# A change to a kernel

A Trainium2 kernel in raw Bass. Each change is traced through the code before it is run; then its result is given, and at the end why.

## The inputs

From the reference program:

~~~python
kernel_name = 'mk_lm_tower_d1_tok_ids512_r4_e95f8c'
~~~

The reference program's inputs, by name, type and shape:

~~~text
x: int32 [32, 512]
L0_tok_byte_emb: float32 [64, 128]
L0_tok_ngram_emb: float32 [6, 25000, 128]
L0_tok_ngram_gates: float32 [6]
L0_tok_W_enc: float32 [128, 256]
L0_tok_b_enc: float32 [128]
L0_attn_WQ: float32 [3, 4, 128, 32]
L0_attn_WK: float32 [3, 4, 128, 32]
L0_attn_WV: float32 [3, 4, 128, 32]
L0_attn_WG: float32 [3, 128, 128]
L0_attn_WO: float32 [3, 128, 128]
L0_attn_gn_w: float32 [3, 128]
L0_attn_gn_b: float32 [3, 128]
L0_attn_ln1_w: float32 [3, 128]
L0_attn_ln1_b: float32 [3, 128]
L0_attn_ln2_w: float32 [3, 128]
L0_attn_ln2_b: float32 [3, 128]
L0_attn_ffn_w1: float32 [3, 128, 512]
L0_attn_ffn_b1: float32 [3, 512]
L0_attn_ffn_w2: float32 [3, 512, 128]
L0_attn_ffn_b2: float32 [3, 128]
L0_ffn_W1: float32 [8, 128, 256]
L0_ffn_b1: float32 [8, 256]
L0_ffn_W2: float32 [8, 256, 128]
L0_ffn_b2: float32 [8, 128]
L0_ffn_Wg: float32 [128, 8]
L0_ffn_bg: float32 [8]
~~~

## The kernel

This version passes the check below. Parts that the changes do not touch are left out, as marked.

~~~python
from contextlib import ExitStack
import numpy as np
import concourse.bass as bass
from concourse import mybir
F32 = mybir.dt.float32
BF16 = mybir.dt.bfloat16
I32 = mybir.dt.int32
U32 = mybir.dt.uint32
ALU = mybir.AluOpType
ACT = mybir.ActivationFunctionType
AX_X = mybir.AxisListType.X
P = 128
S = 512
CH = S // P
H = 128
HEADS = 4
HD = H // HEADS
LAYERS = 3
FFN = 512
FB = FFN // P
VOCAB = 64
GRAMS = (3, 4, 5, 6, 7, 8)
NG = len(GRAMS)
HASHES = 25000
E = 8
EH = 256
EB = EH // P
DONE = 1 << 20
LATER_GATHERS = (7.05, 12.5, 21.34, 22.17, 59.24, 65.47, 86.1, 94.55, 101.98, 104.91, 113.22, 119.36)
LAGS = ((0.13, 11.99), (28.45, 40.29))
EARLY = ((-15.83, 3.58), (12.53, 32.61))
CLOSING = ((2.51, 3.01), (1.38, 3.83))
AT = {
# ... lines 34 to 93 left out
TILE = 512
TC = TILE // P
SETS = 4
EPS = 1e-5
ROW = H + 4
NORMS = 2 * LAYERS
OWN = NORMS - 1
APART = 0.35
WIDE = H + 1
LT_COLS = 4 * H + WIDE + FFN + FB * WIDE
EXPERT_COLS = EH + EB * H + EB + H
def columns(widths):
    at, out = 0, {}
    for name, width in widths:
        out[name] = slice(at, at + width)
        at += width
    return out, at
CONST, CONST_COLS = columns([
    ("cos", CH * 2 * H), ("sin", CH * 2 * H), ("causal", P), ("heads", P), ("eye", P),
    ("before", P), ("gram_scale", NG), ("beyond", 1), ("vocab", 1), ("byte", 1), ("token", CH), ("rank", E),
    ("region", E), ("half", 16), ("tile", 64), ("gram_row", NG),
    ("parity", 2)])
PARAM, PARAM_COLS = columns([
    ("ln1_w", LAYERS), ("ln1_b", LAYERS), ("ln2_w", LAYERS), ("ln2_b", LAYERS), ("gn_w", LAYERS),
    ("gn_b", LAYERS), ("ffn_b1", LAYERS * FB), ("gates", NG), ("bg", E), ("wg", E), ("enc_byte", H),
    ("enc_gram", H), ("byte_emb", VOCAB), ("b_enc", H), ("ffn_b2", LAYERS * WIDE)])
LW, _ = columns([("qk", 2 * H), ("v", H), ("g", H), ("o", WIDE), ("w1", FFN), ("w2", FB * WIDE)])
EW, _ = columns([("w1", EH), ("w2", EB * H), ("b1", EB), ("b2", H)])
def constants(n_tokens):
    c = np.zeros((P, CONST_COLS), np.float32)
    f32 = np.float32
    half = HD // 2
# ... lines 126 to 132 left out
    sign = np.tile([-1.0, 1.0], half)
# ... lines 134 to 150 left out
    c[:, CONST["rank"]] = E - np.arange(E)
    c[:, CONST["region"]] = np.arange(E) * (n_tokens + TILE)
    c[:, CONST["half"]] = -0.5
    c[:, CONST["tile"]] = np.arange(64)
    c[:, CONST["parity"]] = (i[:, None] // HD) % 2 == np.arange(2)[None, :]
    return c
def tower_program(nc, x, gram_table, layer_w, params, consts, expert_w, out):
    n_tokens = out.shape[0]
    batches = n_tokens // S
    pairs = batches // 2
    rows = n_tokens // P
    region = n_tokens + TILE
    tiles = n_tokens // TILE + E - 1
    tiles += -tiles % SETS
    assert tiles + SETS <= 64
    slots = nc.dram_tensor("routed_rows", (E * region + TILE, ROW), F32, kind="Internal").ap()
    with ExitStack() as ctx:
        def sb(name, shape, dt=F32):
            return ctx.enter_context(nc.sbuf_tensor(name, shape, dt))
        def sem(name):
            return ctx.enter_context(nc.semaphore(name))
        def two(make, name, *a):
            return [make(f"{name}{s}", *a) for s in range(2)]
        def halves(name):
            return [[sem(f"{name}{st}_{h}") for h in range(2)] for st in range(2)]
# ... lines 176 to 190 left out
        def const(name):
            return con[:, CONST[name]]
        def param(name, k=None, width=1):
            a = par[:, PARAM[name]]
            return a if k is None else a[:, k * width:(k + 1) * width]
# ... lines 196 to 198 left out
        grams = two(sb, "grams", [P, NG, CH, H])
# ... lines 200 to 203 left out
        X = two(sb, "X", [P, CH, WIDE + 1])
# ... lines 205 to 216 left out
        qk = two(sb, "qk", [P, CH, 2 * H])
        V = two(sb, "V", [P, CH, H])
# ... lines 219 to 222 left out
        qm = two(sb, "qm", [P, 2, HEADS, 2 * P])
# ... lines 224 to 228 left out
        A = [hid[s][:, :, :, :].rearrange("p h (c x) (y q) -> p h c (x y) q", c=2, q=P) for s in range(2)]
        qk2 = [hid[s][:, :, 0:2, :] for s in range(2)]
        squares = two(sb, "squares", [P, CH, WIDE])
# ... lines 232 to 244 left out
        base = sb("base", [P, CH + 1, E])
        def lent(buf, at, shape, dt=F32):
            flat_buf = buf[:, :, :] if len(buf.shape) == 3 else buf[:, :, :, :].rearrange("p a c n -> p (a c) n")
            flat_buf = flat_buf.rearrange("p a n -> p (a n)")
            n = int(np.prod(shape))
            v = flat_buf[:, at:at + n]
            v = v if dt == F32 else v.bitcast(dt)
            return v if len(shape) == 1 else v.rearrange("p (a n) -> p a n", a=shape[0])
        GP = NG * P
# ... lines 254 to 258 left out
        mod_i = [lent(grams[1], n * GP, [NG, P], I32) for n in range(3)]
        quot_i = lent(grams[1], 3 * GP, [NG, P], I32)
        limb_i = lent(qk[0], 0, [NG, P], I32)
        sched = sb("sched", [1, 2, tiles - SETS], I32)
        cnt = sb("cnt", [1, 4, E])
        cnt_i = sb("cnt_i", [1, 2, E], I32)
        cum = sb("cum", [1, E])
        past = lent(squares[0], 0, [tiles - SETS, E])[0:1]
        pastn = lent(squares[1], 0, [tiles - SETS, E])[0:1]
        tiled = sb("tiled", [1, 3, tiles - SETS])
        pad = sb("pad", [P, TC, ROW])
        er = [lent(grams[0], j * TC * ROW, [TC, ROW]) for j in range(SETS)]
        ew = [lent(grams[1], j * EXPERT_COLS, [EXPERT_COLS]) for j in range(SETS)]
        e_id_in = sb("e_id_in", [P, SETS, TC], U32)
        e_id = sb("e_id", [P, SETS, TC], U32)
        exn, exT, ehb, ey = xn + V, xT + zp, sq + [h0[0][0], h0[1][0]], side_n + [h0[0][1], h0[1][1]]
        eh = [hid[j // 2][:, j % 2].rearrange("p (b x) n -> p b (x n)", b=EB) for j in range(SETS)]
        psum = ctx.enter_context(nc.psum_tensor("psum", [P, 8, 512], F32))
        def bank(s, k):
            return psum[:, 4 * s + k, :]
        def chunks(ap):
            return ap.rearrange("p (c n) -> p c n", c=CH)
# ... lines 281 to 317 left out
        sc_p = two(sem, "scores_in_psum")
        sc_s = two(sem, "scores_masked")
        y_p = two(sem, "y_in_psum")
# ... lines 321 to 342 left out
        e_sched = sem("schedule_ready")
        e_pad = two(sem, "regions_padded")
        def each_set(name):
            return [sem(f"{name}{j}") for j in range(SETS)]
        e_in = each_set("tile_and_weights_loaded")
        e_xn = sem("tile_normed")
        e_T = sem("tile_transposed")
        e_xT = sem("tile_transpose_ready")
        e_hp = sem("expert_hidden_in_psum")
        e_hs = sem("expert_hidden_ready")
        e_yp = sem("expert_out_in_psum")
        e_hb = sem("tile_bias_added")
        e_ys = sem("expert_out_ready")
        e_out = each_set("expert_rows_stored")
        block = ctx.enter_context(nc.Block())
        def nth(it, per, k):
            return it * per + (k + 1)
        def wait_apart(eng, signal, value, carrier):
            eng.wait_ge(signal, value)
            eng.sem_inc(carrier, 1)
        ATTEND, FEED = 29.8, 14.4
        FIRST, EMBED, ROUTE = 20, 70.6, 62
        def one_by_one(lag, *parts):
            start = lag
            for part, length in parts:
                for point in part:
                    yield start + point
                start += length
        def by_progress(*streams):
            at = [next(stream) for stream in streams]
            while min(at) < DONE:
                n = at.index(min(at))
                at[n] = next(streams[n], DONE)
        def sequences(s, h, attend, feed):
            for it in range(pairs):
                for l in range(LAYERS):
                    yield attend(it, s, l, h), ATTEND
                    yield feed(it, s, l, h), FEED
        def early(part, after=0):
            for point in part:
                yield after + APART * point
        def beside(s, h, embed, route):
            yield early(embed(0, s, h)), FIRST + ROUTE + LAGS[s][h] - EARLY[s][h]
            for it in range(pairs):
                if it + 1 < pairs:
                    yield embed(it + 1, s, h), EMBED
                    yield route(it, s, h), ROUTE if it + 2 < pairs else ROUTE + EMBED
                else:
                    yield early(route(it, s, h), CLOSING[s][h]), 0
        def main_program(embed, attend, feed, route, *others):
            streams = [(s, h, LAGS[s][h]) for s in range(2) for h in range(2)]
            by_progress(*[one_by_one(lag + FIRST, *sequences(s, h, attend, feed)) for s, h, lag in streams],
                        *[one_by_one(EARLY[s][h], *beside(s, h, embed, route)) for s, h, _ in streams],
                        *[one_by_one(EARLY[s][h], *other(s, h)) for s, h, _ in streams for other in others])
        def at(name, h, l=0):
            return AT[name][h][l]
        def pads_done(group):
            groups = range(group % 2, group + 1, 2)
            blocks = sum(4 if g == 0 else 2 - (2 * g + 3 > n_tokens // TILE) for g in groups)
            return 16 * (E * blocks + (group % 2 == 0))
        def half_chunks(h):
            return range(2 * h, 2 * h + 2)
        CS = [slice(2 * h, 2 * h + 2) for h in range(2)]
        TS = [slice(2 * h * P, (2 * h + 2) * P) for h in range(2)]
        def wide(ap):
            return ap[:, 0:2 * WIDE].rearrange("p (c n) -> p c n", n=WIDE)
        def bank_a(s, h):
            return bank(s, 2 * h)
        def bank_b(s, h):
            return bank(s, 2 * h + 1)
        @block.sync
        def _(sp):
            def padded(row):
                return slots[row:row + TILE, :].rearrange("(p c) w -> p c w", p=P)
            def pad_block(block, group):
                for e in range(E):
                    sp.dma_start(padded(e * region + block * TILE), pad[:, :, :]).then_inc(e_pad[group % 2], 16)
            sp.wait_ge(s_p, 1)
            sp.dma_start(xi[0:rows, 0:P], x[0:batches, :].rearrange("b (q t) -> (b q) t", t=P)).then_inc(s_x, 16)
            sp.dma_start(xi[0:rows - 1, P:P + 7],
                         x[0:batches, :].rearrange("b (q t) -> (b q) t", t=P)[1:rows, 0:7]).then_inc(s_x, 16)
            sp.dma_start(con[:, :], consts).then_inc(s_con, 16)
            sp.dma_start(par[:, :], params).then_inc(s_par, 16)
            sp.dma_start(lw[:, :, :], layer_w.rearrange("l p n -> p l n")).then_inc(s_lw, 16)
            for s in range(2):
                sp.dma_start(xb[s][:, :], x[s:s + 1, :].partition_broadcast(P)).then_inc(x_in[s], 16)
            sp.wait_ge(s_hash_f, 5)
            for block in range(4):
                pad_block(block, 0)
            sp.dma_start(padded(E * region), pad[:, :, :]).then_inc(e_pad[0], 16)
            for it in range(1, pairs):
                if it > 1:
                    sp.wait_ge(e_pad[it % 2], pads_done(it - 2))
                for s in range(2):
                    if 2 * it + 2 + s <= n_tokens // TILE:
                        pad_block(2 * it + 2 + s, it)
                    sp.wait_ge(hot[s], nth(it - 1, 2, 1))
                    sp.dma_start(xb[s][:, :], x[it * 2 + s:it * 2 + s + 1, :].partition_broadcast(P))\
                      .then_inc(x_in[s], 16)
            for s in range(2):
                sp.wait_ge(x_in[s], 16 * pairs)
            def load_rows(off, j):
                sp.dma_start(er[j], slots[off, :].rearrange("(c p) w -> p c w", p=P)).then_inc(e_in[j], 16)
            def load_weights(ex, j):
                sp.dma_start(ew[j], expert_w[ex, :, :].rearrange("a p n -> (a p) n")).then_inc(e_in[j], 16)
            def first(j):
                return slice(j * region, j * region + TILE)
            for h in range(2):
                sp.wait_ge(acc_step[1][h], pairs * NG)
            for j in range(SETS):
                load_weights(slice(j, j + 1), j)
            for h in range(2):
                sp.wait_ge(acc_step[0][h], pairs * NG)
            for s in range(2):
                sp.wait_ge(r_done[s], 16 * CH * pairs)
            for group in (pairs - 2, pairs - 1):
                sp.wait_ge(e_pad[group % 2], pads_done(group))
            for j in range(SETS):
                load_rows(first(j), j)
            for j in range(SETS):
                sp.wait_ge(e_hb, j + 1)
                load_rows(first(SETS + j), j)
                sp.wait_ge(e_yp, j + 1)
                load_weights(slice(SETS + j, SETS + j + 1), j)
            sp.wait_ge(e_sched, 1)
            with sp.Fori(1, tiles // SETS) as it:
                for j in range(SETS):
                    tile = (it - 1) * SETS + j
                    sp.wait_ge(e_hb, nth(it, SETS, j))
                    off = sp.value_load(sched[0:1, 0, bass.ds(tile, 1)], min_val=0, max_val=E * region)
                    ex = sp.value_load(sched[0:1, 1, bass.ds(tile, 1)], min_val=0, max_val=E - 1)
                    load_rows(bass.ds(off, TILE), j)
                    sp.wait_ge(e_yp, nth(it, SETS, j))
                    load_weights(bass.ds(ex, 1), j)
            for j in range(SETS):
                sp.wait_ge(e_in[j], (tiles // SETS + 1) * 32)
        @block.gpsimd
        def _(pool):
            pool.memset(xi[:, :], 0).then_inc(s_p, 1)
# ... lines 482 to 486 left out
            def times(k):
                return mult_i[:, k:k + 1].to_broadcast([P, NG * P])
            def flat(a):
                return a.rearrange("p g n -> p (g n)")
# ... lines 491 to 503 left out
            def link(ins):
                step[0] += 1
                ins.then_inc(s_pool, 1)
                pool.wait_ge(s_pool, step[0])
            def gathered(it, s, h):
                for n in range(2 * NG):
                    yield (1.25 * n - 15, 4.2 * n, LATER_GATHERS[n])[min(it, 2)]
                    if n == 0 and it:
                        pool.wait_ge(acc_step[s][h], it * NG)
                    g, c = n // 2, 2 * h + n % 2
                    at = (it * 2 + s) * CH + c
                    pool.indirect_dma_start(grams[s][:, g, c, :], None, gram_table,
                                            bass.IndirectOffsetOnAxis(ap=idx_all[:, g, at:at + 1], axis=0))\
                        .then_inc(g_done[s][h], 16)
            def gathers(s, h):
                for it in range(pairs):
                    yield gathered(it, s, h), (FIRST + LAGS[s][h] - EARLY[s][h], 72, 3 * (ATTEND + FEED))[min(it, 2)]
            def norm_rstd(it, s, k, h):
                pool.wait_ge(n_ss[s][h], nth(it, OWN, k))
                pool.tensor_tensor(rstd[s][:, CS[h]], ss[s][:, CS[h]], const("half")[:, 0:2], ALU.pow)\
                    .then_inc(n_rstd[s][h], 1)
            def rstd_in_place(ap):
                return pool.tensor_tensor(ap, ap, const("half")[:, 0:2].unsqueeze(2), ALU.pow)
            def embed(it, s, h):
                yield at("pool rstd0", h)
                pool.wait_ge(x0_mom[s], nth(it, 2, h))
                rstd_in_place(side_mom[s][:, CS[h], 1:2]).then_inc(x0_scale[s], 1)
                yield at("pool rstd", h)
                pool.wait_ge(x0_ss[s], nth(it, 2, h))
                pool.tensor_tensor(rstd0[s][:, CS[h]], ss0[s][:, CS[h]], const("half")[:, 0:2], ALU.pow)\
                    .then_inc(x0_r[s], 1)
            def attend(it, s, l, h):
                if l:
                    yield at("pool rstd1", h, l)
                    norm_rstd(it, s, 2 * l - 1, h)
                yield at("pool gr", h, l)
                n = CH * HEADS // 2
                c = slice(h * n, (h + 1) * n)
                pool.wait_ge(y_ms[s], nth(it * LAYERS + l, 2, h))
                pool.tensor_tensor(gr[s][:, c], ms[s][:, c], const("half")[:, 0:n], ALU.pow).then_inc(y_r[s], 1)
            def feed(it, s, l, h):
                yield at("pool rstd2", h, l)
                norm_rstd(it, s, 2 * l, h)
            def route(it, s, h):
                yield at("pool rstd_r", h)
                pool.wait_ge(r_mom[s], nth(it, 2, h))
                rstd_in_place(row[s][:, CS[h], H + 2:H + 3]).then_inc(r_scale[s], 1)
                yield at("pool scatter", h)
                pool.wait_ge(r_slot[s], nth(it, 2, h))
                pool.wait_ge(e_pad[max(it - 1, 0) % 2], pads_done(max(it - 1, 0)))
                for c in half_chunks(h):
                    pool.indirect_dma_start(slots, bass.IndirectOffsetOnAxis(ap=slot[s][:, c:c + 1], axis=0),
                                            row[s][:, c, :], None).then_inc(r_done[s], 16)
            main_program(embed, attend, feed, route, gathers)
            for s in range(2):
                for h in range(2):
                    pool.wait_ge(g_done[s][h], pairs * (16 * NG * 2))
            with pool.Fori(0, tiles // SETS) as it:
                for j in range(SETS):
                    wait_apart(pool, e_ys, nth(it, SETS, j + 2), waits_passed)
                    for c in range(TC):
                        pool.indirect_dma_start(out, bass.IndirectOffsetOnAxis(ap=e_id[:, j, c:c + 1], axis=0),
                                                ey[j][:, c, :], None, bounds_check=n_tokens - 1, oob_is_err=False)\
                            .then_inc(e_out[j], 16)
            for j in range(SETS):
                pool.wait_ge(e_out[j], (tiles // SETS) * (16 * TC))
        @block.scalar
        def _(act):
            act.wait_ge(s_par, 16)
            act.activation(gate[:, :], param("gates"), ACT.Tanh, scale=0.5).then_inc(s_gate_t, 1)
            def embed(it, s, h):
                yield at("act accT", h)
                act.wait_ge(accT_p[s], nth(it, 2, h))
                act.activation(side_T[s][:, TS[h]], bank_b(s, h)[:, 0:2 * P], ACT.Copy).then_inc(accT_s[s], 1)
                yield at("act h0", h)
                act.wait_ge(h0_p[s], nth(it, 2, h))
                act.activation(h0[s][it % 2][:, CS[h], :], chunks(bank_b(s, h))[:, 0:2, :], ACT.Copy).then_inc(h0_s[s], 1)
                yield at("act ss0", h)
                act.wait_ge(x0_s[s], nth(it, 2, h))
                square_sums(ss0, squares0, X0, s, h, x0_ss[s])
            def square_sums(dst, scratch, src, s, h, ready):
                for c in half_chunks(h):
                    last = act.activation(scratch[s][:, c, :], src[s][:, c, 1:], ACT.Square, scale=float(H) ** -0.5,
                                          accum_out=dst[s][:, c:c + 1])
                last.then_inc(ready, 1)
            def norm_apply(s, h, src, scale):
                for c in half_chunks(h):
                    last = act.activation(xn[s][:, c, :], src[s][:, c, 1:WIDE], ACT.Copy, scale=scale[s][:, c:c + 1])
                last.then_inc(n_out[s][h], 1)
            def norm_T(it, s, k, h, src, w, b):
                act.wait_ge(xT_p[s][h], nth(it, NORMS, k))
                act.activation(xT[s][:, TS[h]], src[:, 0:2 * P], ACT.Identity, bias=b, scale=w).then_inc(xT_s[s][h], 1)
            def attend(it, s, l, h):
                k = it * LAYERS + l
# ... lines 598 to 610 left out
                yield at("act sq", h, l)
                act.wait_ge(y_p[s], nth(k, 2, h))
                act.activation(sq[s][:, CS[h], :], chunks(bank_a(s, h))[:, 0:2, :], ACT.Square)
                act.activation(zp[s][:, TS[h]], bank_a(s, h)[:, 0:2 * P], ACT.Copy, scale=param("gn_w", l))\
# ... lines 615 to 643 left out
            def route(it, s, h):
                yield at("act rT", h)
                act.wait_ge(rT_p[s], nth(it, 2, h))
                act.activation(side_T[s][:, TS[h]], bank_b(s, h)[:, 0:2 * P], ACT.Copy).then_inc(rT_s[s], 1)
            main_program(embed, attend, feed, route)
            def copy_T(it, j):
                act.wait_ge(e_T, nth(it, SETS, j))
                act.activation(exT[j][:, :], bank(j % 2, 0), ACT.Copy).then_inc(e_xT, 1)
            def relu(it, j):
                for b in range(EB):
                    act.wait_ge(e_hp, nth(it, SETS * EB, EB * j + b))
                    act.activation(eh[j][:, b, :], bank(j % 2, 1 + b), ACT.Relu,
                                   bias=ew[j][:, EW["b1"]][:, b:b + 1]).then_inc(e_hs, 1)
            for j in (0, 1):
                copy_T(0, j)
            with act.Fori(0, tiles // SETS) as it:
                relu(it, 0)
                copy_T(it, 2)
                relu(it, 1)
# ... lines 663 to 668 left out
        def _(dve):
            step = [0]
            def link(ins):
                step[0] += 1
                ins.then_inc(s_v, 1)
                dve.wait_ge(s_v, step[0])
            dve.wait_ge(s_x, 32)
            link(dve.tensor_copy(xf, xi[:, :]))
            def byte(j):
                return xf[:, j:j + P]
# ... lines 679 to 698 left out
            def reduce_mod(dst, src):
                link(dve.tensor_scalar(quot_i, src, 1.0 / HASHES, None, ALU.mult))
                link(dve.tensor_copy(quot, quot_i))
                return dve.scalar_tensor_tensor(dst, quot, -float(HASHES), src, ALU.mult, ALU.add)
# ... lines 703 to 719 left out
            dve.tensor_tensor(hv, hv, const("gram_row").unsqueeze(2).to_broadcast([P, NG, P]), ALU.add)\
# ... lines 721 to 735 left out
            def split_pemb():
                rest = pemb[:, :]
                for n in range(3):
                    link(dve.tensor_copy(pemb_part[:, n, :], rest))
                    if n < 2:
                        link(dve.tensor_tensor(pemb_rest[:, :], rest, pemb_part[:, n, :], ALU.subtract))
                        rest = pemb_rest[:, :]
                for n, rows in enumerate((slice(0, VOCAB), slice(VOCAB, P))):
                    dve.tensor_copy(pemb_bf[rows, 0, :], pemb_part[rows, n, :])
                dve.tensor_copy(pemb_bf[0:VOCAB, 1, :], pemb_part[0:VOCAB, 2, :])
                link(dve.memset(pemb_bf[VOCAB:P, 1, :], 0.0))
            split_pemb()
            dve.tensor_copy(before_bf[:, :], const("before"))
            dve.memset(ones_bf[:, :], 1.0)
            dve.memset(pad[:, :, :], 0.0)
            dve.tensor_copy(base[:, 0, :], const("region"))
# ... lines 752 to 756 left out
            def centred(w):
                link(dve.tensor_reduce(w[:, :, 0:1], w[:, :, 1:], axis=AX_X, op=ALU.add))
                link(dve.tensor_scalar(w[:, :, 0:1], w[:, :, 0:1], 1.0 / H, None, ALU.mult))
                link(dve.tensor_tensor(w[:, :, 1:], w[:, :, 1:], w[:, :, 0:1].to_broadcast([P, w.shape[1], H]), ALU.subtract))
# ... lines 761 to 790 left out
            def norm_apply(s, h, src, scale):
                dve.tensor_tensor(xn[s][:, CS[h], :], src[s][:, CS[h], 1:WIDE],
                                  scale[s][:, CS[h]].unsqueeze(2).to_broadcast([P, 2, H]), ALU.mult).then_inc(n_out[s][h], 1)
            def side_norm(s, h, src, moments, ready):
                for c in half_chunks(h):
                    last = dve.bn_stats(side_stats[s][:, c, :], src[:, c, :])
                link(last)
                for c in half_chunks(h):
                    last = dve.bn_aggr(moments[:, c, :], side_stats[s][:, c, :])
                link(last)
                dve.tensor_scalar(moments[:, CS[h], 1:2], moments[:, CS[h], 1:2], EPS, None, ALU.add).then_inc(ready, 1)
            def side_norm_apply(s, h, src, moments, dst):
                for c in half_chunks(h):
                    last = dve.tensor_scalar(dst[:, c, :], src[:, c, :], moments[:, c, 0:1], moments[:, c, 1:2],
                                             ALU.subtract, ALU.mult)
                return last
            def embed(it, s, h):
# ... lines 808 to 811 left out
                dve.tensor_scalar(onehot[s][:, TS[h]], xb[s][:, TS[h]], const("byte"), None,
                                  ALU.is_equal).then_inc(hot[s], 1)
                dve.wait_ge(g_done[s][h], (it + 1) * (16 * NG * 2))
                acc = side_n[s][:, CS[h], :]
                for g in range(NG):
# ... lines 817 to 820 left out
                    else:
                        dve.wait_ge(acc_step[s][h], nth(it, NG, g - 1))
                        last = dve.scalar_tensor_tensor(acc, grams[s][:, g, CS[h], :], gate[:, g:g + 1], acc,
                                                        ALU.mult, ALU.add)
# ... lines 825 to 831 left out
            def attend(it, s, l, h):
# ... lines 833 to 845 left out
                link(dve.tensor_tensor(qk2[s][:, h].rearrange("p c (m t) -> p (c m) t", t=2),
                                  b.rearrange("p (m t) -> p m t", t=2)[:, :, ::-1],
                                  sin_v[:, cs, :].rearrange("p c (m t) -> p (c m) t", t=2), ALU.mult))
                dve.tensor_tensor(qk[s][:, cs, :], qk[s][:, cs, :], qk2[s][:, h], ALU.add).then_inc(rope[s], 1)
                yield at("dve sw", h, l)
                dve.wait_ge(tg_s[s], nth(k, 2, h))
# ... lines 852 to 856 left out
                dve.tensor_tensor(kv[s][:, 2 * h:2 * h + own, :], a[:, 0:own * H].rearrange("p (c n) -> p c n", n=H),
                                  const("heads").unsqueeze(1).to_broadcast([P, own, H]), ALU.mult).then_inc(kv_m[s], 1)
                dve.wait_ge(kv_m[s], nth(k, 2, h))
                if h == 1:
# ... lines 861 to 863 left out
                for m in range(2):
                    yield at(f"dve mask{m}", h, l)
                    dve.wait_ge(sc_p[s], nth(k, 4, 2 * h + m))
                    dve.tensor_tensor(A[s][:, h, m], chunks((a, b)[m]), causal.unsqueeze(1).to_broadcast([P, HEADS, P]),
                                      ALU.mult).then_inc(sc_s[s], 1)
# ... lines 869 to 882 left out
            def feed(it, s, l, h):
                k = it * LAYERS + l
                cs = CS[h]
                yield at("dve x", h, l)
                dve.wait_ge(ff_p[s], nth(k, 2, h))
                dve.wait_ge(y1_s[s], nth(k, 2, h))
                dve.tensor_tensor(X[s][:, cs, 0:WIDE], wide(bank_a(s, h)), Y1[s][:, cs, 0:WIDE], ALU.add).then_inc(x_s[s], 1)
            def route(it, s, h):
# ... lines 891 to 893 left out
                if it:
                    dve.wait_ge(r_done[s], it * (16 * CH))
                dve.wait_ge(x_s[s], nth(it * LAYERS + LAYERS - 1, 2, h))
                token = row[s][:, cs, H:H + 1].bitcast(I32)
                dve.tensor_scalar(token, token, float(2 * S), None, ALU.add)
# ... lines 899 to 906 left out
                def each(a):
                    return a.unsqueeze(2).to_broadcast([P, 2, E])
# ... lines 909 to 933 left out
                link(dve.tensor_scalar(slot[s][:, cs], slot_f[s][:, cs], 0.0, None, ALU.add))
                dve.tensor_copy(slot_f[s][:, cs], slot[s][:, cs]).then_inc(r_slot[s], 1)
            main_program(embed, attend, feed, route)
            later = tiles - SETS
            tile_no = con[0:1, CONST["tile"]][:, 0:later]
            link(dve.tensor_tensor(cnt[0:1, 0, :], base[0:1, 0, :], con[0:1, CONST["region"]], ALU.subtract))
            link(dve.tensor_scalar(cnt_i[0:1, 0, :], cnt[0:1, 0, :], -1.0, 0.0, ALU.add, ALU.max))
            link(dve.tensor_scalar(cnt_i[0:1, 0, :], cnt_i[0:1, 0, :], TILE.bit_length() - 1, None,
                                   ALU.logical_shift_right))
            link(dve.tensor_copy(cnt[0:1, 1, :], cnt_i[0:1, 0, :]))
            link(dve.tensor_copy(cum[0:1, 0:1], cnt[0:1, 1, 0:1]))
# ... lines 945 to 950 left out
                                   cnt[0:1, 1, :].unsqueeze(1).to_broadcast([1, later, E]), ALU.mult))
            link(dve.tensor_reduce(tiled[0:1, 1, :], pastn, axis=AX_X, op=ALU.add))
            link(dve.tensor_tensor(tiled[0:1, 2, :], tile_no, tiled[0:1, 1, :], ALU.subtract))
            link(dve.tensor_scalar(tiled[0:1, 2, :], tiled[0:1, 2, :], float(TILE), float(TILE), ALU.mult, ALU.add))
            link(dve.scalar_tensor_tensor(tiled[0:1, 2, :], tiled[0:1, 0, :], float(region), tiled[0:1, 2, :],
                                          ALU.mult, ALU.add))
            link(dve.tensor_scalar(sched[0:1, 0, :], tiled[0:1, 2, :], float(E * region), None, ALU.min))
            dve.tensor_scalar(sched[0:1, 1, :], tiled[0:1, 0, :], float(E - 1), None, ALU.min).then_inc(e_sched, 1)
            def normed(it, j, first=False):
                dve.wait_ge(e_in[j], (it + 1) * 32)
                for c in range(TC):
                    last = dve.tensor_scalar(exn[j][:, c, :], er[j][:, c, 0:H], er[j][:, c, H + 1:H + 2],
                                             er[j][:, c, H + 2:H + 3], ALU.subtract, ALU.mult)
                last.then_inc(e_xn, 1)
                if not first:
                    dve.wait_ge(e_ys, nth(it - 1, SETS, j + 2))
                dve.tensor_tensor(ehb[j][:, :, :], er[j][:, :, 0:H],
                                  ew[j][:, EW["b2"]].unsqueeze(1).to_broadcast([P, TC, H]), ALU.add)
                dve.tensor_copy(e_id_in[:, j, :].unsqueeze(2), er[j][:, :, H:H + 1].bitcast(U32)).then_inc(e_hb, 1)
            def result(it, j, first=False):
                dve.wait_ge(e_yp, nth(it, SETS, j))
                dve.wait_ge(e_hb, nth(it, SETS, j))
                if not first:
                    wait_apart(dve, e_out[j], it * (16 * TC), waits_passed)
                dve.tensor_copy(e_id[:, j, :], e_id_in[:, j, :])
                dve.tensor_tensor(ey[j][:, :, :], chunks(bank(j % 2, 3)), ehb[j][:, :, :], ALU.add).then_inc(e_ys, 1)
            def tiles_of(it, first=False):
                for j in range(SETS):
                    if j == 0:
                        normed(it, SETS - 1, first)
                    else:
                        normed(it + 1, j - 1)
                    result(it, j, first)
            dve.sem_inc(e_ys, 2)
            for j in range(SETS - 1):
                normed(0, j, first=True)
            tiles_of(0, first=True)
            with dve.Fori(1, tiles // SETS) as it:
                tiles_of(it)
        @block.tensor
        def _(pe):
            def mm(dst, lhsT, rhs, start=True, stop=True):
                return pe.matmul(dst, lhsT, rhs, start=start, stop=stop)
            pe.wait_ge(s_con, 16)
# ... lines 995 to 999 left out
            mm(psum[0:VOCAB, 2, 0:H], param("byte_emb"), param("enc_byte"))
            mm(psum[VOCAB:P, 2, 0:H], param("byte_emb"), param("enc_byte")).then_inc(s_hash_T, 1)
            pe.wait_ge(s_hash_f, 5)
            def transposes(dst, src, cs):
                for c in cs:
                    last = pe.transpose(dst[:, c * P:(c + 1) * P], src[:, c, :], eye)
                return last
            def half_transposes(dst, src, h):
                for c in half_chunks(h):
                    last = pe.transpose(dst[:, (c % 2) * P:(c % 2 + 1) * P], src[:, c, :], eye)
                return last
            def norm_T(it, s, k, h, dst):
                pe.wait_ge(n_out[s][h], nth(it, NORMS, k))
                half_transposes(dst, xn[s], h).then_inc(xT_p[s][h], 1)
            def chunk(c):
                return slice(c * P, (c + 1) * P)
            def embed(it, s, h):
                yield at("pe accT", h)
                pe.wait_ge(acc_step[s][h], (it + 1) * NG)
                if it:
                    pe.wait_ge(f_s[s], nth((it - 1) * LAYERS + 1, 4, 2 * h + 1))
                half_transposes(bank_b(s, h), side_n[s], h).then_inc(accT_p[s], 1)
                yield at("pe h0", h)
                pe.wait_ge(accT_s[s], nth(it, 2, h))
                pe.wait_ge(hot[s], nth(it, 2, h))
                if it:
                    pe.wait_ge(sc_s[s], nth((it - 1) * LAYERS + 2, 4, 2 * h + 1))
                for c in half_chunks(h):
                    mm(bank_b(s, h)[:, chunk(c % 2)], side_T[s][:, chunk(c)], param("enc_gram"), c % 2 == 0, False)
# ... lines 1029 to 1032 left out
            def attend(it, s, l, h):
# ... lines 1034 to 1046 left out
                for c in half_chunks(h):
                    mm(a[:, chunk(c % 2)], xT[s][:, chunk(c)], lw[:, l, LW["v"]])
                mm(a[:, 2 * P:], lw[:, l, LW["g"]], xT[s][:, TS[h]]).then_inc(proj_p[s], 1)
                yield at("pe qkT", h, l)
                pe.wait_ge(rope[s], nth(k, 2, h))
# ... lines 1052 to 1063 left out
                for i in range(2):
                    for r in range(2):
# ... lines 1066 to 1068 left out
                        if i == 1:
                            last.then_inc(sc_p[s], 1)
                yield at("pe values", h, l)
                pe.wait_ge(kv_s[s], nth(k, 2, h))
# ... lines 1073 to 1076 left out
                for c in half_chunks(h):
                    i = c % 2
                    for n in range(HEADS):
                        d = slice(n * HD, (n + 1) * HD)
                        last = mm(a[d, chunk(i)], V[s][:, c, d], A[s][:, h, n // 2, 2 * i + n % 2, :], False, i == 1)
                last.then_inc(y_p[s], 1)
                yield at("pe ms", h, l)
                pe.wait_ge(y_sq[s], nth(k, 2, h))
# ... lines 1085 to 1124 left out
            def route(it, s, h):
# ... lines 1126 to 1143 left out
                mm(b[:, 0:2 * E], before_bf[:, :], p)
                mm(b[:, 2 * E:4 * E], ones_bf[:, :], p).then_inc(r_pos[s], 1)
            main_program(embed, attend, feed, route)
            def turn(it, j):
                pe.wait_ge(e_xn, nth(it, SETS, j))
                transposes(bank(j % 2, 0), exn[j], range(TC)).then_inc(e_T, 1)
            def up(it, j):
                pe.wait_ge(e_xT, nth(it, SETS, j))
                pe.wait_ge(e_in[j], (it + 1) * 32)
                for b in range(EB):
                    mm(bank(j % 2, 1 + b), ew[j][:, EW["w1"]][:, chunk(b)], exT[j][:, :]).then_inc(e_hp, 1)
            def down(it, j):
                pe.wait_ge(e_hs, nth(it, SETS * EB, EB * j + EB - 1))
                pe.wait_ge(e_ys, nth(it, SETS, j))
                for c in range(TC):
                    for b in range(EB):
                        last = mm(bank(j % 2, 3)[:, chunk(c)], eh[j][:, b, chunk(c)],
                                  ew[j][:, EW["w2"]][:, chunk(b)], b == 0, b == EB - 1)
                last.then_inc(e_yp, 1)
            for j in (0, 1):
                turn(0, j)
            with pe.Fori(0, tiles // SETS) as it:
                up(it, 0)
                turn(it, 2)
                up(it, 1)
# ... lines 1169 to 1179 left out
    def t(name):
        return a["L0_attn_" + name]
    def heads(w):
        return w.transpose(0, 2, 1, 3).reshape(LAYERS, H, H)
    def col(v):
        return v.reshape(-1, P).T
    def widened(w):
        return np.concatenate([np.zeros_like(w[..., :1]), w], -1)
    def rep(v):
        return np.broadcast_to(v.reshape(1, -1), (P, v.size))
# ... lines 1190 to 1196 left out
    w2 = a["L0_ffn_W2"].reshape(E, EB, P, H).transpose(0, 2, 1, 3).reshape(E, P, -1)
    b1 = a["L0_ffn_b1"].reshape(E, EB, P).transpose(0, 2, 1)
    b2 = np.broadcast_to(a["L0_ffn_b2"][:, None, :], (E, P, H))
    expert_w = np.concatenate([a["L0_ffn_W1"], w2, b1, b2], 2)
    x = a["x"]
    n_tokens = x.size
# ... lines 1203 to 1206 left out
def kernel(**inputs):
    import concourse.bacc as bacc
    from concourse.bass_utils import run_bass_kernel_spmd
    nc = bacc.Bacc("TRN2", target_bir_lowering=False, num_devices=1)
    batches = np.shape(inputs["x"])[0]
    arrays = {k: np.ascontiguousarray(v) for k, v in packed(inputs).items()}
    args = [nc.dram_tensor(k, v.shape, mybir.dt.from_np(v.dtype), kind="ExternalInput").ap()
            for k, v in arrays.items()]
    out = nc.dram_tensor("out", (batches * S, H), F32, kind="ExternalOutput").ap()
    tower_program(nc, *args, out)
    r = run_bass_kernel_spmd(nc, [arrays], core_ids=[0])
    return r.results[0]["out"].reshape(batches, S, H)
~~~

## The check

Each version is built for the chip and then run in the instruction-level simulator with its race detector on. The run must end, and the outputs must be finite and agree with the reference within bounds. A version can fail by a data race, a semaphore race, a deadlock, NaN or inf, wrong values, a read of memory that it has not written, or a refusal by the build. The simulator fills memory that was never written with NaN and refuses most reads of bytes that still belong to an earlier tile. The race detector takes semaphore waits and drains, with what follows from them, as order. Queue order serves between TensorE's matmuls and transposes, except in the row-tile case below; on another engine it does not order a compute instruction's write after an earlier compute instruction's read, whatever the distance. It also counts as data races, when nothing orders them, two engines on one PSUM bank and 32-partition quadrant, reads included; two matmuls from different row tiles of one tiling mode into one bank and quadrant; and two Pool instructions in which different Q7 cores both read or both write the same 16 partitions, the cores being counted from each operand's start partition. A wait on an engine's compute instruction covers its earlier compute instructions. Most reads of SBUF or PSUM bytes last written under another tensor's name are refused, padding included.

## Change 1, to the kernel above

~~~diff
--- before.py
+++ after.py
@@ -94,6 +94,8 @@
 TILE = 512
 TC = TILE // P
 SETS = 4
+SUB = 256
+SC = SUB // P
 EPS = 1e-5
 ROW = H + 4
 NORMS = 2 * LAYERS
@@ -111,7 +113,7 @@
 CONST, CONST_COLS = columns([
     ("cos", CH * 2 * H), ("sin", CH * 2 * H), ("causal", P), ("heads", P), ("eye", P),
     ("before", P), ("gram_scale", NG), ("beyond", 1), ("vocab", 1), ("byte", 1), ("token", CH), ("rank", E),
-    ("region", E), ("half", 16), ("tile", 64), ("gram_row", NG),
+    ("region", E), ("half", 16), ("tile", 80), ("gram_row", NG),
     ("parity", 2)])
 PARAM, PARAM_COLS = columns([
     ("ln1_w", LAYERS), ("ln1_b", LAYERS), ("ln2_w", LAYERS), ("ln2_b", LAYERS), ("gn_w", LAYERS),
@@ -151,7 +153,7 @@
     c[:, CONST["rank"]] = E - np.arange(E)
     c[:, CONST["region"]] = np.arange(E) * (n_tokens + TILE)
     c[:, CONST["half"]] = -0.5
-    c[:, CONST["tile"]] = np.arange(64)
+    c[:, CONST["tile"]] = np.arange(80)
     c[:, CONST["parity"]] = (i[:, None] // HD) % 2 == np.arange(2)[None, :]
     return c
 def tower_program(nc, x, gram_table, layer_w, params, consts, expert_w, out):
@@ -160,9 +162,10 @@
     pairs = batches // 2
     rows = n_tokens // P
     region = n_tokens + TILE
-    tiles = n_tokens // TILE + E - 1
-    tiles += -tiles % SETS
-    assert tiles + SETS <= 64
+    tiles = n_tokens // SUB + E - 1
+    units = -(-tiles // (2 * SETS)) * SETS
+    later = 2 * units
+    assert E == 2 * SETS and later <= 80 and units >= 2 * SETS
     slots = nc.dram_tensor("routed_rows", (E * region + TILE, ROW), F32, kind="Internal").ap()
     with ExitStack() as ctx:
         def sb(name, shape, dt=F32):
@@ -259,16 +262,18 @@
         mod_i = [lent(grams[1], n * GP, [NG, P], I32) for n in range(3)]
         quot_i = lent(grams[1], 3 * GP, [NG, P], I32)
         limb_i = lent(qk[0], 0, [NG, P], I32)
-        sched = sb("sched", [1, 2, tiles - SETS], I32)
+        sched = sb("sched", [1, 2, later], I32)
         cnt = sb("cnt", [1, 4, E])
         cnt_i = sb("cnt_i", [1, 2, E], I32)
         cum = sb("cum", [1, E])
-        past = lent(squares[0], 0, [tiles - SETS, E])[0:1]
-        pastn = lent(squares[1], 0, [tiles - SETS, E])[0:1]
-        tiled = sb("tiled", [1, 3, tiles - SETS])
+        past = lent(qk[0], 0, [later, E])[0:1]
+        pastn = lent(qk[1], 0, [later, E])[0:1]
+        tiled = sb("tiled", [1, 3, later])
         pad = sb("pad", [P, TC, ROW])
         er = [lent(grams[0], j * TC * ROW, [TC, ROW]) for j in range(SETS)]
-        ew = [lent(grams[1], j * EXPERT_COLS, [EXPERT_COLS]) for j in range(SETS)]
+        ew = [lent(grams[1], j * EXPERT_COLS, [EXPERT_COLS]) for j in range(4)] + \
+             [lent(grams[0], SETS * TC * ROW, [EXPERT_COLS])] + \
+             [lent(qm[0], j * EXPERT_COLS, [EXPERT_COLS]) for j in range(3)]
         e_id_in = sb("e_id_in", [P, SETS, TC], U32)
         e_id = sb("e_id", [P, SETS, TC], U32)
         exn, exT, ehb, ey = xn + V, xT + zp, sq + [h0[0][0], h0[1][0]], side_n + [h0[0][1], h0[1][1]]
@@ -344,7 +349,8 @@
         e_pad = two(sem, "regions_padded")
         def each_set(name):
             return [sem(f"{name}{j}") for j in range(SETS)]
-        e_in = each_set("tile_and_weights_loaded")
+        e_in = each_set("rows_loaded")
+        e_w = each_set("weights_loaded")
         e_xn = sem("tile_normed")
         e_T = sem("tile_transposed")
         e_xT = sem("tile_transpose_ready")
@@ -441,41 +447,53 @@
                       .then_inc(x_in[s], 16)
             for s in range(2):
                 sp.wait_ge(x_in[s], 16 * pairs)
-            def load_rows(off, j):
-                sp.dma_start(er[j], slots[off, :].rearrange("(c p) w -> p c w", p=P)).then_inc(e_in[j], 16)
-            def load_weights(ex, j):
-                sp.dma_start(ew[j], expert_w[ex, :, :].rearrange("a p n -> (a p) n")).then_inc(e_in[j], 16)
-            def first(j):
-                return slice(j * region, j * region + TILE)
+            def load_rows(off, j, t):
+                sp.dma_start(er[j][:, SC * t:SC * (t + 1), :],
+                             slots[off, :].rearrange("(c p) w -> p c w", p=P)).then_inc(e_in[j], 16)
+            def load_weights(ex, j, t):
+                sp.dma_start(ew[2 * j + t], expert_w[ex, :, :].rearrange("a p n -> (a p) n")).then_inc(e_w[j], 16)
+            def first_weights(j):
+                for t in range(2):
+                    load_weights(slice(2 * j + t, 2 * j + t + 1), j, t)
             for h in range(2):
                 sp.wait_ge(acc_step[1][h], pairs * NG)
-            for j in range(SETS):
-                load_weights(slice(j, j + 1), j)
+            for j in range(2):
+                first_weights(j)
             for h in range(2):
                 sp.wait_ge(acc_step[0][h], pairs * NG)
+            sp.wait_ge(y_p[0], nth(pairs * LAYERS - 1, 2, 1))
+            for j in range(2, SETS):
+                first_weights(j)
             for s in range(2):
                 sp.wait_ge(r_done[s], 16 * CH * pairs)
             for group in (pairs - 2, pairs - 1):
                 sp.wait_ge(e_pad[group % 2], pads_done(group))
             for j in range(SETS):
-                load_rows(first(j), j)
+                for t in range(2):
+                    e = 2 * j + t
+                    load_rows(slice(e * region, e * region + SUB), j, t)
+            sp.wait_ge(e_sched, 1)
+            def next_rows(it, j):
+                sp.wait_ge(e_hb, nth(it, SETS, j))
+                for t in range(2):
+                    off = sp.value_load(sched[0:1, 0, bass.ds(it * 2 * SETS + (2 * j + t), 1)],
+                                        min_val=0, max_val=E * region)
+                    load_rows(bass.ds(off, SUB), j, t)
+            def next_weights(it, j):
+                sp.wait_ge(e_yp, nth(it, SETS, j))
+                for t in range(2):
+                    ex = sp.value_load(sched[0:1, 1, bass.ds(it * 2 * SETS + (2 * j + t), 1)],
+                                       min_val=0, max_val=E - 1)
+                    load_weights(bass.ds(ex, 1), j, t)
+            with sp.Fori(0, units // SETS) as it:
+                next_rows(it, 0)
+                for j in range(1, SETS):
+                    next_rows(it, j)
+                    next_weights(it, j - 1)
+                next_weights(it, SETS - 1)
             for j in range(SETS):
-                sp.wait_ge(e_hb, j + 1)
-                load_rows(first(SETS + j), j)
-                sp.wait_ge(e_yp, j + 1)
-                load_weights(slice(SETS + j, SETS + j + 1), j)
-            sp.wait_ge(e_sched, 1)
-            with sp.Fori(1, tiles // SETS) as it:
-                for j in range(SETS):
-                    tile = (it - 1) * SETS + j
-                    sp.wait_ge(e_hb, nth(it, SETS, j))
-                    off = sp.value_load(sched[0:1, 0, bass.ds(tile, 1)], min_val=0, max_val=E * region)
-                    ex = sp.value_load(sched[0:1, 1, bass.ds(tile, 1)], min_val=0, max_val=E - 1)
-                    load_rows(bass.ds(off, TILE), j)
-                    sp.wait_ge(e_yp, nth(it, SETS, j))
-                    load_weights(bass.ds(ex, 1), j)
-            for j in range(SETS):
-                sp.wait_ge(e_in[j], (tiles // SETS + 1) * 32)
+                sp.wait_ge(e_in[j], (units // SETS + 1) * 32)
+                sp.wait_ge(e_w[j], (units // SETS + 1) * 32)
         @block.gpsimd
         def _(pool):
             pool.memset(xi[:, :], 0).then_inc(s_p, 1)
@@ -558,7 +576,7 @@
             for s in range(2):
                 for h in range(2):
                     pool.wait_ge(g_done[s][h], pairs * (16 * NG * 2))
-            with pool.Fori(0, tiles // SETS) as it:
+            with pool.Fori(0, units // SETS) as it:
                 for j in range(SETS):
                     wait_apart(pool, e_ys, nth(it, SETS, j + 2), waits_passed)
                     for c in range(TC):
@@ -566,7 +584,7 @@
                                                 ey[j][:, c, :], None, bounds_check=n_tokens - 1, oob_is_err=False)\
                             .then_inc(e_out[j], 16)
             for j in range(SETS):
-                pool.wait_ge(e_out[j], (tiles // SETS) * (16 * TC))
+                pool.wait_ge(e_out[j], (units // SETS) * (16 * TC))
         @block.scalar
         def _(act):
             act.wait_ge(s_par, 16)
@@ -652,11 +670,14 @@
             def relu(it, j):
                 for b in range(EB):
                     act.wait_ge(e_hp, nth(it, SETS * EB, EB * j + b))
-                    act.activation(eh[j][:, b, :], bank(j % 2, 1 + b), ACT.Relu,
-                                   bias=ew[j][:, EW["b1"]][:, b:b + 1]).then_inc(e_hs, 1)
+                    for t in range(2):
+                        c = slice(SUB * t, SUB * (t + 1))
+                        last = act.activation(eh[j][:, b, c], bank(j % 2, 1 + b)[:, c], ACT.Relu,
+                                              bias=ew[2 * j + t][:, EW["b1"]][:, b:b + 1])
+                    last.then_inc(e_hs, 1)
             for j in (0, 1):
                 copy_T(0, j)
-            with act.Fori(0, tiles // SETS) as it:
+            with act.Fori(0, units // SETS) as it:
                 relu(it, 0)
                 copy_T(it, 2)
                 relu(it, 1)
@@ -934,11 +955,10 @@
                 link(dve.tensor_scalar(slot[s][:, cs], slot_f[s][:, cs], 0.0, None, ALU.add))
                 dve.tensor_copy(slot_f[s][:, cs], slot[s][:, cs]).then_inc(r_slot[s], 1)
             main_program(embed, attend, feed, route)
-            later = tiles - SETS
             tile_no = con[0:1, CONST["tile"]][:, 0:later]
             link(dve.tensor_tensor(cnt[0:1, 0, :], base[0:1, 0, :], con[0:1, CONST["region"]], ALU.subtract))
             link(dve.tensor_scalar(cnt_i[0:1, 0, :], cnt[0:1, 0, :], -1.0, 0.0, ALU.add, ALU.max))
-            link(dve.tensor_scalar(cnt_i[0:1, 0, :], cnt_i[0:1, 0, :], TILE.bit_length() - 1, None,
+            link(dve.tensor_scalar(cnt_i[0:1, 0, :], cnt_i[0:1, 0, :], SUB.bit_length() - 1, None,
                                    ALU.logical_shift_right))
             link(dve.tensor_copy(cnt[0:1, 1, :], cnt_i[0:1, 0, :]))
             link(dve.tensor_copy(cum[0:1, 0:1], cnt[0:1, 1, 0:1]))
@@ -951,21 +971,25 @@
                                    cnt[0:1, 1, :].unsqueeze(1).to_broadcast([1, later, E]), ALU.mult))
             link(dve.tensor_reduce(tiled[0:1, 1, :], pastn, axis=AX_X, op=ALU.add))
             link(dve.tensor_tensor(tiled[0:1, 2, :], tile_no, tiled[0:1, 1, :], ALU.subtract))
-            link(dve.tensor_scalar(tiled[0:1, 2, :], tiled[0:1, 2, :], float(TILE), float(TILE), ALU.mult, ALU.add))
+            link(dve.tensor_scalar(tiled[0:1, 2, :], tiled[0:1, 2, :], float(SUB), float(SUB), ALU.mult, ALU.add))
             link(dve.scalar_tensor_tensor(tiled[0:1, 2, :], tiled[0:1, 0, :], float(region), tiled[0:1, 2, :],
                                           ALU.mult, ALU.add))
             link(dve.tensor_scalar(sched[0:1, 0, :], tiled[0:1, 2, :], float(E * region), None, ALU.min))
             dve.tensor_scalar(sched[0:1, 1, :], tiled[0:1, 0, :], float(E - 1), None, ALU.min).then_inc(e_sched, 1)
-            def normed(it, j, first=False):
+            def normed(it, j):
                 dve.wait_ge(e_in[j], (it + 1) * 32)
                 for c in range(TC):
                     last = dve.tensor_scalar(exn[j][:, c, :], er[j][:, c, 0:H], er[j][:, c, H + 1:H + 2],
                                              er[j][:, c, H + 2:H + 3], ALU.subtract, ALU.mult)
                 last.then_inc(e_xn, 1)
+            def biased(it, j, first=False):
+                dve.wait_ge(e_w[j], (it + 1) * 32)
                 if not first:
                     dve.wait_ge(e_ys, nth(it - 1, SETS, j + 2))
-                dve.tensor_tensor(ehb[j][:, :, :], er[j][:, :, 0:H],
-                                  ew[j][:, EW["b2"]].unsqueeze(1).to_broadcast([P, TC, H]), ALU.add)
+                for t in range(2):
+                    c = slice(SC * t, SC * (t + 1))
+                    dve.tensor_tensor(ehb[j][:, c, :], er[j][:, c, 0:H],
+                                      ew[2 * j + t][:, EW["b2"]].unsqueeze(1).to_broadcast([P, SC, H]), ALU.add)
                 dve.tensor_copy(e_id_in[:, j, :].unsqueeze(2), er[j][:, :, H:H + 1].bitcast(U32)).then_inc(e_hb, 1)
             def result(it, j, first=False):
                 dve.wait_ge(e_yp, nth(it, SETS, j))
@@ -977,15 +1001,21 @@
             def tiles_of(it, first=False):
                 for j in range(SETS):
                     if j == 0:
-                        normed(it, SETS - 1, first)
+                        normed(it, SETS - 1)
                     else:
                         normed(it + 1, j - 1)
                     result(it, j, first)
+                    if j < 2:
+                        biased(it, j + 2, first)
+                    else:
+                        biased(it + 1, j - 2)
             dve.sem_inc(e_ys, 2)
             for j in range(SETS - 1):
-                normed(0, j, first=True)
+                normed(0, j)
+            for j in range(2):
+                biased(0, j, first=True)
             tiles_of(0, first=True)
-            with dve.Fori(1, tiles // SETS) as it:
+            with dve.Fori(1, units // SETS) as it:
                 tiles_of(it)
         @block.tensor
         def _(pe):
@@ -1149,20 +1179,23 @@
                 transposes(bank(j % 2, 0), exn[j], range(TC)).then_inc(e_T, 1)
             def up(it, j):
                 pe.wait_ge(e_xT, nth(it, SETS, j))
-                pe.wait_ge(e_in[j], (it + 1) * 32)
+                pe.wait_ge(e_w[j], (it + 1) * 32)
                 for b in range(EB):
-                    mm(bank(j % 2, 1 + b), ew[j][:, EW["w1"]][:, chunk(b)], exT[j][:, :]).then_inc(e_hp, 1)
+                    for t in range(2):
+                        c = slice(SUB * t, SUB * (t + 1))
+                        last = mm(bank(j % 2, 1 + b)[:, c], ew[2 * j + t][:, EW["w1"]][:, chunk(b)], exT[j][:, c])
+                    last.then_inc(e_hp, 1)
             def down(it, j):
                 pe.wait_ge(e_hs, nth(it, SETS * EB, EB * j + EB - 1))
                 pe.wait_ge(e_ys, nth(it, SETS, j))
                 for c in range(TC):
                     for b in range(EB):
                         last = mm(bank(j % 2, 3)[:, chunk(c)], eh[j][:, b, chunk(c)],
-                                  ew[j][:, EW["w2"]][:, chunk(b)], b == 0, b == EB - 1)
+                                  ew[2 * j + c // SC][:, EW["w2"]][:, chunk(b)], b == 0, b == EB - 1)
                 last.then_inc(e_yp, 1)
             for j in (0, 1):
                 turn(0, j)
-            with pe.Fori(0, tiles // SETS) as it:
+            with pe.Fori(0, units // SETS) as it:
                 up(it, 0)
                 turn(it, 2)
                 up(it, 1)
~~~

### Trace

1. The hunks, in order.
 - Constants: `SUB = 256`, `SC = 2`; the `"tile"` constant grows from 64 to 80 columns.
 - Sizes: `tiles`, new `units`, new `later`, new assertion.
 - Buffers: `sched`, `tiled` get `later` columns. `past`, `pastn` move from `squares` to `qk`. `ew` becomes eight views: four in `grams[1]`, one in `grams[0]`, three in `qm[0]`.
 - Semaphores: `e_in` now counts rows only, and `e_w` counts weights.
 - Sync: new loaders, a new wait on `y_p[0]`, and a loop from 0.
 - Pool: loop counts use `units`.
 - Scalar: `relu` splits into two column halves.
 - Vector: the shift and scale use `SUB`; `normed` is split into `normed` and `biased`, in a new order.
 - Tensor: `up` has two matmuls per bank, waiting on `e_w`; `down` picks weights by `c // SC`.

2. Extents. `EXPERT_COLS` = 256 + 256 + 2 + 128 = 642. `grams` holds 6·4·128 = 3072 floats. `er` takes 4·4·132 = 2112 there, and `ew[4]` ends at 2754. Four sets in `grams[1]` end at 2568. `qm` holds 2·4·256 = 2048, and three sets end at 1926. `later <= 80` gives `past` at most 640 floats, and `qk` holds 1024. All fit without overlap. `lent` flattens the 4-D `qm` by its existing branch.

3. Does the schedule cover every tile? Taking 16384 tokens as an example: `tiles` = 64 + 7 = 71, `units` = ceil(71/8)·4 = 36, `later` = 72, so nine trips of eight subtiles. Counting one tile for an empty expert, the sum is at most 71, so 72 suffice. The index `it * 2 * SETS + (2 * j + t)` runs from 0 to 71. The first eight subtiles are the experts' first 256 rows, and the second subtile has schedule offset `(0) * SUB + SUB`, matching. The shift is `SUB.bit_length() - 1` = 8. Entries past the end clamp to `E * region`, where 512 padded rows exist and 256 are read. Token ids travel with the rows, so the layout `(c p)` over 256 rows is consistent. The widths chosen keep the bound plausible.

4. Is `qk` free when the vector engine writes `past`? Its readers include the tensor engine's transposes under "pe qkT" and its matmuls under "pe kv", and the vector engine's own `tensor_tensor(qk...)`. The own read increments `rope`, which the tensor engine awaits; its scores increment `sc_p`, which the vector engine awaits for each half. The later `ff_p` wait covers all earlier tensor instructions as well. The moved scratch is therefore ordered. Sets `ew` and `er` do not touch `qk`.

5. Is `qm[0]` free when the DMA writes `ew[5..7]`? SP executes `sp.wait_ge(y_p[0], nth(pairs * LAYERS - 1, 2, 1))`, which is 6·pairs. `y_p[0]` rises once per half and layer, so that total means both halves of the last layer. The value matmuls come after the score matmuls that read the query, on the same engine, so the wait covers those reads. The writer of `qm` precedes those reads. The writing lines are left out in attend, and no printed line reads `qm` otherwise. `ew[4]` in `grams[0]` follows the `acc_step[0]` waits; `ew[0..3]` follow `acc_step[1]`.

6. DMA counts. Two row DMAs give 32 on `e_in[j]`; two weight DMAs give 32 on `e_w[j]`. The Trainium skill's page "DMA: Bandwidth & Descriptors" says only the full count shows landing, and that several transfers sharing a semaphore can mislead. Here the next pair of rows waits `e_hb` nth(it,4,j), after `normed` and `biased` of that tile. The next weights wait `e_yp`, after `up` and `down`, and come behind `next_rows(it, j)` on SP, so `biased(it, j)` has passed its `e_w` wait and read `b2`. The scalar reads of `b1` precede `e_hs`, which `down` awaits. So neither a bytes race nor a mixed count remains. Final waits of (units/4 + 1)·32 match one initial round plus all trips.

7. Vector order by hand. Before the trips: `normed(0,0..2)`, `biased(0,0)`, `biased(0,1)`. Trip 0: normed(0,3), result(0,0), biased(0,2); normed(1,0), result(0,1), biased(0,3); normed(1,1), result(0,2), biased(1,0); normed(1,2), result(0,3), biased(1,1). `e_hb` rises in tile order 1, 2, 3, and so on, and each result finds its bias done.
 - `ehb` and `e_id_in` reuse: `biased(1,0)` waits `e_ys` ≥ nth(0,4,2) = 3, which is 2 from `sem_inc` plus result(0,0). At trip it the value is 4(it−1)+j+3, reached by result(it−1,j).
 - `normed` lost the `e_ys` wait. It writes `exn[j]`, whose reader `turn` precedes `down`, and `result` of the former tile awaited `e_yp`. Closed.

8. Does the SP order deadlock? Order per trip: rows 0, rows 1, weights 0, rows 2, weights 1, rows 3, weights 2, weights 3. normed(1,0) needs rows 0, which needs `e_hb` 1: done. normed(1,1) needs rows 1, `e_hb` 2: done. biased(1,0) needs weights 0: `e_yp` 1, already met by result(0,0). normed(1,2) needs rows 2, `e_hb` 3, from biased(0,2), behind weights 0: done. biased(1,1) needs weights 1, `e_yp` 2: done. Trip 1: normed(1,3) needs rows 3 behind weights 1: `e_hb` 4 is done. biased(1,2) needs weights 2, `e_yp` 3, met; biased(1,3) needs weights 3, `e_yp` 4, met by result(0,3). The last trip's normed and biased for it+1 find the extra round loaded. `up(it, 2)` needs only `e_yp` and `e_hb` of the previous trip. No cycle appears. `e_sched` is raised before the first `normed`, so SP's wait ends.

9. PSUM in `up`. Two matmuls write columns 0:256 and 256:512 of one bank, each with start. The Trainium skill's PSUM page says `first_mm` clears bits, not data, and nothing accumulates afterwards here, so the first half stays. `e_hp` rises after the second, hence once per b as before. `relu` issues two activations and increments `e_hs` once, after the second; the wait covers both. Scalar bank reads stay behind `e_hp`, and the tensor engine's next write keeps its former `e_hs` ordering, as the counts per b are unchanged.

10. `down` with c = 0,1 reads `ew[2j]` and c = 2,3 reads `ew[2j+1]`, agreeing with `er` halves, `relu` halves and `biased` halves. Both operands start at partition 0, so the two-input vector adds are legal. The extra SBUF is under 1 KiB; the total cannot be formed from printed lines.

11. Weighing: nothing found fails. The riskiest new access is the weight DMA into `qm[0]`, closed by the wait on `y_p[0]` at 6·pairs. Residual doubt lies in unprinted uses of `qm` and in the space total. The forecast is a pass.

Verdict before the run: it passes the check (chance of passing: 85 in 100).

### Result

The version passed the check. It also gave the right result on a Trainium2 chip.

## Why change 1 passed

A near version failed with a data race:

~~~text
RaceCondition: Single-core race (core 0)
WRITE(qm0) without proper synchronization with prior op READ(qm0) which is PE instruction #9297, but this WRITE is only synchronized with PE instructions through #9285. The current op is SDMA packets on HWDGE queue of SP (qSPDynamicHW) engines 0,1,2,3,4,5,6,7,8,9,10,11,12,13,14,15 (#308 on engine 0).
Prior Instruction I-34673 :  PE Matmult wait:S[states_masked0]>=90 out=[dt.float32@psum_set+1024:[[4096, 128], [1, 256]]] in=[dt.float32@qm0_set+1024:[[2048, 64], [256, 2], [1, 128]], dt.float32@qkT0_set+768:[[1024, 64], [1, 128]]] start_tensor_calc=True stop_tensor_calc=True tile_size=(64, 128) tile_position=(0, 0) 
[cut]
~~~

From that version to this one:

~~~diff
--- before.py
+++ after.py
@@ -462,5 +462,5 @@
             for h in range(2):
                 sp.wait_ge(acc_step[0][h], pairs * NG)
-            sp.wait_ge(sc_p[0], nth(pairs * LAYERS - 1, 2, 1))
+            sp.wait_ge(y_p[0], nth(pairs * LAYERS - 1, 2, 1))
             for j in range(2, SETS):
                 first_weights(j)
~~~

The place most easily broken is the storage of `ew[5]` to `ew[7]`. The change lends them from `qm[0]`, which the tensor engine still reads as the query operand of the last attention layer. SP must not start these DMAs before those reads end.

The protecting line is `sp.wait_ge(y_p[0], nth(pairs * LAYERS - 1, 2, 1))`. Its value is 6·pairs. `y_p[0]` rises twice per layer (once per half), so 6·pairs is its final count. The value matmuls follow the score matmuls on the same engine, and the stated checker rule is that a wait on an engine's compute instruction covers its earlier compute instructions.

The near version waited for the same 6·pairs on `sc_p[0]`. The vector engine's `nth(k, 4, 2 * h + m)` shows that semaphore rising four times per layer, to 12·pairs. The wait was therefore met halfway through and ordered nothing about the last layers.

The message names the pair: an SP-queue write of `qm0` against PE instruction #9297, a matmul reading `qm0` and `qkT0`, while the write was synchronized only through #9285. That matmul is likely a score matmul. The order up to #9285 likely comes from the other waits, such as `acc_step[0]`. The deciding rule comes from the counts in the code, and the message confirms it.

The trace in hindsight. Step 5 decided it: it computed 6·pairs and matched it to both halves of the last layer on `y_p[0]`. Step 8 is false where it says "`up(it, 2)` needs only `e_yp` and `e_hb`": its own waits are on `e_xT` and `e_w[2]`, and the others act through other engines, such as SP's loads. The finding of no cycle stands. Recounted and right: 642, 2754, 2568, 1926, 640, and 36 units with 72 subtiles for 16384 tokens.

The writer of `qm` in step 5 rested on left-out lines. The pass settles the doubts about unprinted uses of `qm` and about space, for the simulator run; the right result on the chip was reported separately.

To carry over. When a change lends a buffer still in use to a DMA, find its last reader and compare the awaited value with the semaphore's full count. The same number can be final on one semaphore and only the halfway point on another that rises twice as often.
